# A change to a kernel

A Trainium2 kernel in Tile. Each change is traced through the code before it is run; then its result is given, and at the end why.

## The inputs

From the reference program:

~~~python
kernel_name = 'mk_seq_postln_d2_jaxref_r8_9fad40'
~~~

The reference program's inputs, by name, type and shape:

~~~text
L0_attn_x: float32 [32, 256, 128]
L0_attn_Wq: float32 [128, 128]
L0_attn_Wk: float32 [128, 128]
L0_attn_Wv: float32 [128, 128]
L0_attn_Wp: float32 [128, 128]
L0_attn_bp: float32 [128]
L0_attn_rel_embed: float32 [256, 128]
L0_ffn_router_w: float32 [128, 14]
L0_ffn_rms_w: float32 [14, 128]
L0_ffn_w1: float32 [14, 128, 256]
L0_ffn_w2: float32 [14, 256, 128]
L0_ffn_rms_w_s: float32 [2, 128]
L0_ffn_w1_s: float32 [2, 128, 256]
L0_ffn_w2_s: float32 [2, 256, 128]
L1_attn_ln1_g: float32 [128]
L1_attn_ln1_b: float32 [128]
L1_attn_Wk: float32 [128, 128]
L1_attn_Wv: float32 [128, 128]
L1_attn_Wr: float32 [128, 128]
L1_attn_Wo: float32 [128, 128]
L1_attn_time_decay: float32 [128]
L1_attn_time_first: float32 [128]
L1_attn_mix_k: float32 [128]
L1_attn_mix_v: float32 [128]
L1_attn_mix_r: float32 [128]
L1_attn_ln2_g: float32 [128]
L1_attn_ln2_b: float32 [128]
L1_attn_Wfk: float32 [128, 512]
L1_attn_Wfv: float32 [512, 128]
L1_attn_Wfr: float32 [128, 128]
L1_ffn_ln1_w: float32 [128]
L1_ffn_ln1_b: float32 [128]
L1_ffn_in_proj_w: float32 [384, 128]
L1_ffn_in_proj_b: float32 [384]
L1_ffn_out_proj_w: float32 [128, 128]
L1_ffn_out_proj_b: float32 [128]
L1_ffn_ln2_w: float32 [128]
L1_ffn_ln2_b: float32 [128]
L1_ffn_router_w: float32 [8, 128]
L1_ffn_w1: float32 [8, 128, 256]
L1_ffn_w2: float32 [8, 256, 128]
~~~

## The kernel

This version passes the check below. Parts that the changes do not touch are left out, as marked.

~~~python
import math
from contextlib import ExitStack
import concourse.bass as bass
import concourse.tile as tile
from concourse import mybir
from concourse.masks import make_identity
F32 = mybir.dt.float32
AF = mybir.ActivationFunctionType
ALU = mybir.AluOpType
AX = mybir.AxisListType
PSUM = bass.MemoryType.PSUM
P = 128
B, N, D, NH, HD = 32, 256, 128, 16, 8
OCT = 4
OB = 8
NT = 16
QS = 1.0 / math.sqrt(HD)
LN_EPS = 1e-5
def bc(ap, shape):
    return ap.to_broadcast(list(shape))
class Kernel:
    def __init__(self, ctx, tc, ins, out):
        self.ctx, self.tc, self.nc = ctx, tc, tc.nc
        self.ins, self.out = ins, out
        self.turn = 0
        self.cst = ctx.enter_context(tc.tile_pool(name="cst", bufs=1))
        self.small = ctx.enter_context(tc.tile_pool(name="small", bufs=2))
        self.constants()
        self.X = [
            self.cst.tile([P, NT, D], F32, tag=f"X{o}", name=f"X{o}") for o in range(OCT)
        ]
        self.load_x(0)
    def load_x(self, o):
        src = self.ins["L0_attn_x"][OB * o : OB * (o + 1)]
        self.nc.sync.dma_start(out=self.X[o], in_=src.rearrange("b (f p) c -> p (b f) c", p=P))
    def constants(self):
        nc, cst = self.nc, self.cst
        self.ident = cst.tile([P, P], F32, tag="ident", name="ident")
        make_identity(nc, self.ident)
        self.eps = {}
        for key, v in (("ln", LN_EPS), ("rms", 1.1920929e-07)):
            t = cst.tile([P, 1], F32, tag=f"eps_{key}", name=f"eps_{key}")
            nc.gpsimd.memset(t, v)
            self.eps[key] = t
        self.m16 = self.block_mask("m16", 16)
        self.m4 = self.block_mask("m4", 4)
    def block_mask(self, name, n):
# ... lines 48 to 51 left out
        nc.gpsimd.affine_select(
            out=t, in_=t, compare_op=ALU.is_ge, fill=0.0, base=0,
            pattern=[[-w, n]], channel_multiplier=1,
        )
        nc.gpsimd.affine_select(
            out=t, in_=t, compare_op=ALU.is_ge, fill=0.0, base=w - 1,
            pattern=[[w, n]], channel_multiplier=-1,
        )
        return t
    def causal(self, name, w, neg, tmp):
        nc = self.nc
        n = P // w
        m = tmp.tile([P, n, w], F32, tag="causal", name=f"{name}_m")
        nc.gpsimd.memset(m, neg)
        nc.gpsimd.affine_select(
            out=m, in_=m, compare_op=ALU.is_gt, fill=0.0, base=0,
            pattern=[[w, n], [1, w]], channel_multiplier=-1,
        )
        nc.gpsimd.affine_select(
            out=m, in_=m, compare_op=ALU.is_ge, fill=0.0, base=0,
            pattern=[[-w, n], [0, w]], channel_multiplier=1,
        )
        nc.gpsimd.affine_select(
            out=m, in_=m, compare_op=ALU.is_ge, fill=0.0, base=w - 1,
            pattern=[[w, n], [0, w]], channel_multiplier=-1,
        )
        t = self.cst.tile([P, w], F32, tag=name, name=name)
        nc.vector.tensor_reduce(t, m.rearrange("p r j -> p j r"), AX.X, ALU.add)
        return t
    def copy(self, out, in_):
        self.turn += 1
        if self.turn % 2:
            self.nc.scalar.copy(out, in_)
        else:
            self.nc.vector.tensor_copy(out, in_)
    def affine(self, out, in_, scale, bias):
        self.turn += 1
        if self.turn % 2:
            self.nc.scalar.activation(out, in_, AF.Identity, bias=bias, scale=scale)
        else:
            self.nc.vector.tensor_scalar(out, in_, scale, bias, ALU.mult, ALU.add)
    def col(self, name):
        ap = self.ins[name]
# ... lines 95 to 97 left out
    def row(self, name, pool=None):
        t = (pool or self.w).tile([P, D], F32, tag=f"r_{name}", name=f"r_{name}")
        self.nc.sync.dma_start(out=t, in_=self.ins[name].partition_broadcast(P))
        return t
    def mat(self, name, pool=None):
        ap = self.ins[name]
        t = (pool or self.w).tile(list(ap.shape), F32, tag=f"w_{name}", name=f"w_{name}")
        self.nc.sync.dma_start(out=t, in_=ap)
        return t
    def stat(self, tag, shape):
        return self.small.tile([P, *shape], F32, tag=tag, name=tag)
    def inv_std(self, total, eps, n):
        sd = self.stat("sd", [n])
        self.nc.scalar.activation(sd, total, AF.Sqrt, bias=self.eps[eps], scale=1.0 / D)
        r = self.stat("rstd", [n])
        self.nc.vector.reciprocal(r, sd)
        return r
    def square_sum(self, x, sq, n):
        self.nc.scalar.activation(sq, x, AF.Square)
        v = self.stat("vsum", [n])
        self.nc.vector.tensor_reduce(v, sq, AX.X, ALU.add)
        return v
    def normalize(self, out, x, sq, n):
        nc = self.nc
        shape = [P, n, D]
        s = self.stat("lnsum", [n])
        nc.vector.tensor_reduce(s, x, AX.X, ALU.add)
        m = self.stat("lnmean", [n])
        nc.vector.tensor_scalar(m, s, 1.0 / D, None, ALU.mult)
        nc.gpsimd.tensor_sub(out, x, bc(m.unsqueeze(2), shape))
        r = self.inv_std(self.square_sum(out, sq, n), "ln", n)
        nc.vector.tensor_tensor(out, out, bc(r.unsqueeze(2), shape), ALU.mult)
    def transposes(self, pool, tag, src, take):
        n = src.shape[1]
        for t0 in range(0, n, 4):
            k = min(4, n - t0)
            ps = pool.tile([P, 4, P], F32, tag=tag, name=f"tr_{tag}")
            for t in range(k):
                self.nc.tensor.transpose(ps[:, t, :], src[:, t0 + t, :], self.ident)
            take(t0, ps[:, :k, :])
    def softmax_small(self, out, logits, n, e):
        nc = self.nc
        shape = [P, n, e]
        m = self.stat("smm", [n])
        nc.vector.tensor_reduce(m, logits, AX.X, ALU.max)
        nc.vector.tensor_tensor(out, logits, bc(m.unsqueeze(2), shape), ALU.subtract)
        nc.scalar.activation(out, out, AF.Exp)
        s = self.stat("sms", [n])
        nc.vector.tensor_reduce(s, out, AX.X, ALU.add)
        r = self.stat("smr", [n])
        nc.vector.reciprocal(r, s)
        nc.vector.tensor_tensor(out, out, bc(r.unsqueeze(2), shape), ALU.mult)
    def top2(self, probs, irev, n, e):
        nc = self.nc
        shape = [P, n, e]
        ir = bc(irev.unsqueeze(1), shape)
        def first_max(p, tag):
            m = self.stat("t2m", [n])
            nc.vector.tensor_reduce(m, p, AX.X, ALU.max)
            c = self.stat("t2c", [n, e])
            nc.vector.tensor_tensor(c, p, bc(m.unsqueeze(2), shape), ALU.is_equal)
            nc.vector.tensor_tensor(c, c, ir, ALU.mult)
            f = self.stat("t2f", [n])
            nc.vector.tensor_reduce(f, c, AX.X, ALU.max)
            sel = self.stat(tag, [n, e])
            nc.vector.tensor_tensor(sel, ir, bc(f.unsqueeze(2), shape), ALU.is_equal)
            return sel
        s1 = first_max(probs, "t2s1")
        rest = self.stat("t2r", [n, e])
        nc.vector.scalar_tensor_tensor(rest, s1, -2.0, probs, ALU.mult, ALU.add)
        s2 = first_max(rest, "t2s2")
        nc.vector.tensor_tensor(s1, s1, s2, ALU.add)
        return s1
    def iota_rev(self, e):
        t = self.w.tile([P, e], F32, tag=f"irev{e}", name=f"irev{e}")
        self.nc.gpsimd.iota(
            t, pattern=[[-1, e]], base=e, channel_multiplier=0,
# ... lines 175 to 405 stand in the diff
        w, ins = self.w, self.ins
        self.rms = w.tile([P, 16], F32, tag="rms", name="rms")
        nc.sync.dma_start(out=self.rms[:, 0:14], in_=ins["rmsT"])
        nc.sync.dma_start(out=self.rms[:, 14:16], in_=ins["rmssT"])
        self.router0 = self.mat("L0_ffn_router_w")
        self.r_mats = {
            n: self.mat(f"L1_attn_{n}") for n in ("Wk", "Wv", "Wr", "Wo", "Wfk", "Wfr")
        }
        self.wfv = w.tile([P, 4, D], F32, tag="wfv", name="wfv")
        nc.sync.dma_start(
            out=self.wfv, in_=ins["L1_attn_Wfv"].rearrange("(k p) e -> p k e", p=P)
        )
        self.r_cols = {
            n: self.col(f"L1_attn_{n}")
            for n in (
                "ln1_g", "ln1_b", "ln2_g", "ln2_b", "time_decay", "time_first",
                "mix_k", "mix_v", "mix_r",
            )
        }
        self.f_cols = {n: self.col(f"L1_ffn_{n}") for n in ("ln1_w", "ln1_b", "ln2_w", "ln2_b")}
        self.f_bias = w.tile([P, 3], F32, tag="f_bias", name="f_bias")
        nc.sync.dma_start(
            out=self.f_bias, in_=ins["L1_ffn_in_proj_b"].rearrange("(k p) -> p k", p=P)
        )
        self.in_proj = self.mat("inT")
        self.out_proj = self.mat("outT")
        self.out_bias = self.row("L1_ffn_out_proj_b")
        self.router1 = self.mat("router1T")
    def experts(self, pools, xt, acc, gates, w1, w2, n_gated, n_plain, func):
        nc = self.nc
        ps_h, ps_y, work = pools
        def up(e):
            parts = []
            for c in range(2):
                ps = ps_h.tile([P, 512], F32, tag="h", name="ps_h")
                nc.tensor.matmul(
                    ps, w1[:, e, P * c : P * (c + 1)], xt, start=True, stop=True
                )
                a = work.tile([P, 512], F32, tag="hid", name="hid", bufs=6)
                nc.scalar.activation(a, ps, func)
                parts.append(a)
            return parts
        def down(e, parts):
            y = ps_y.tile([P, 4, D], F32, tag="y", name="ps_y")
            for t in range(4):
                for c in range(2):
                    nc.tensor.matmul(
                        y[:, t, :], parts[c][:, P * t : P * (t + 1)], w2[:, e, c, :],
                        start=(c == 0), stop=(c == 1),
                    )
            if e >= n_gated:
                nc.vector.tensor_tensor(acc, acc, y, ALU.add)
                return
            for t in range(4):
                nc.vector.scalar_tensor_tensor(
                    acc[:, t, :], y[:, t, :], gates[:, t, e : e + 1], acc[:, t, :],
                    ALU.mult, ALU.add,
                )
        last = None
        for e in range(n_gated + n_plain):
            parts = up(e)
            if last is not None:
                down(*last)
            last = (e, parts)
        down(*last)
    def moe0(self):
        nc, tc, ins = self.nc, self.tc, self.ins
        with ExitStack() as ctx:
            wp = ctx.enter_context(tc.tile_pool(name="m_w", bufs=1))
            work = ctx.enter_context(tc.tile_pool(name="m_2", bufs=2))
            ps_t = ctx.enter_context(tc.tile_pool(name="m_t", bufs=2, space=PSUM))
            ps_h = ctx.enter_context(tc.tile_pool(name="m_h", bufs=3, space=PSUM))
            ps_y = ctx.enter_context(tc.tile_pool(name="m_y", bufs=3, space=PSUM))
            w1 = wp.tile([P, 16, 256], F32, tag="w1", name="w1")
            w2 = wp.tile([P, 16, 2, D], F32, tag="w2", name="w2")
            for e in range(16):
                a, b = (
                    (ins["L0_ffn_w1"][e], ins["L0_ffn_w2"][e])
                    if e < 14
                    else (ins["L0_ffn_w1_s"][e - 14], ins["L0_ffn_w2_s"][e - 14])
# ... lines 486 to 490 left out
                nc.gpsimd.tensor_scalar(
                    w1[:, e, :], w1[:, e, :], self.rms[:, e : e + 1], None, ALU.mult
                )
            irev = self.iota_rev(14)
            def route(o):
                x = self.X[o]
                xh = work.tile([P, NT, D], F32, tag="xh", name="xh", bufs=1)
                ms = self.square_sum(x, xh, NT)
                r = self.inv_std(ms, "rms", NT)
                nc.gpsimd.tensor_mul(xh, x, bc(r.unsqueeze(2), [P, NT, D]))
                xt = work.tile([P, NT, P], F32, tag="xt", name="xt", bufs=1)
                xht = work.tile([P, NT, P], F32, tag="xht", name="xht")
                self.transposes(ps_t, "t", x, lambda t0, ps: self.copy(xt[:, t0 : t0 + 4], ps))
                lg = ps_t.tile([P, NT, 14], F32, tag="t", name="ps_lg")
                for t in range(NT):
                    nc.tensor.matmul(lg[:, t, :], xt[:, t, :], self.router0, start=True, stop=True)
                self.transposes(ps_t, "t", xh, lambda t0, ps: self.copy(xht[:, t0 : t0 + 4], ps))
                pr = work.tile([P, NT, 14], F32, tag="pr", name="pr")
                self.softmax_small(pr, lg, NT, 14)
                sel = self.top2(pr, irev, NT, 14)
                nc.vector.tensor_tensor(pr, pr, sel, ALU.mult)
                s = self.stat("gs", [NT])
                nc.vector.tensor_reduce(s, pr, AX.X, ALU.add)
                nc.vector.tensor_scalar(s, s, 1e-9, None, ALU.add)
                rg = self.stat("gr", [NT])
                nc.vector.reciprocal(rg, s)
                nc.vector.tensor_tensor(pr, pr, bc(rg.unsqueeze(2), [P, NT, 14]), ALU.mult)
                return xht, pr
            ahead = route(0)
            for o in range(OCT):
                x = self.X[o]
                xht, pr = ahead
                if o + 1 < OCT:
                    ahead = route(o + 1)
                for t0 in range(0, NT, 4):
                    self.experts(
                        (ps_h, ps_y, work),
                        xht[:, t0 : t0 + 4].rearrange("p t n -> p (t n)"),
                        x[:, t0 : t0 + 4], pr[:, t0 : t0 + 4], w1, w2, 14, 2, AF.Silu,
                    )
                sq = work.tile([P, NT, D], F32, tag="sq", name="sq")
                self.normalize(x, x, sq, NT)
    def rwkv(self):
        nc, tc = self.nc, self.tc
        UB, UT = 4, 8
        with ExitStack() as ctx:
            wp = ctx.enter_context(tc.tile_pool(name="r_w", bufs=1))
            two = ctx.enter_context(tc.tile_pool(name="r_2", bufs=2))
            ps_t = ctx.enter_context(tc.tile_pool(name="r_t", bufs=2, space=PSUM))
            ps_m = ctx.enter_context(tc.tile_pool(name="r_m", bufs=4, space=PSUM))
            ps_o = ctx.enter_context(tc.tile_pool(name="r_o", bufs=2, space=PSUM))
            c, m = self.r_cols, self.r_mats
            mixed = {}
            for n in ("k", "v", "r"):
                mix = c[f"mix_{n}"]
                w = m[f"W{n}"]
                rest = wp.tile([P, 1], F32, tag=f"rest_{n}", name=f"rest_{n}")
                nc.vector.tensor_scalar(rest, mix, -1.0, 1.0, ALU.mult, ALU.add)
                now = wp.tile([P, D], F32, tag=f"now_{n}", name=f"now_{n}")
                before = wp.tile([P, D], F32, tag=f"before_{n}", name=f"before_{n}")
                nc.vector.tensor_scalar(now, w, mix, None, ALU.mult)
                nc.vector.tensor_scalar(before, w, rest, None, ALU.mult)
                mixed[n] = (now, before)
            wfk = wp.tile([P, 4 * D], F32, tag="wfk", name="wfk")
            nc.vector.tensor_scalar(wfk, m["Wfk"], 0.5, None, ALU.mult)
            ed = wp.tile([P, 1], F32, tag="ed", name="ed")
            nc.scalar.activation(ed, c["time_decay"], AF.Exp)
            ew1 = wp.tile([P, 1], F32, tag="ew1", name="ew1")
            nc.scalar.activation(ew1, ed, AF.Exp, scale=-1.0)
            ew = wp.tile([P, N], F32, tag="ew", name="ew")
            nc.vector.tensor_copy(ew, bc(ew1, [P, N]))
            nt = {}
            for n in ("xn", "yn"):
                nt[n] = []
                for i in range(2):
                    t = wp.tile([P, UB, N + 1], F32, tag=f"{n}{i}", name=f"{n}{i}")
                    nc.gpsimd.memset(t[:, :, 0:1], 0.0)
                    nt[n].append(t)
            def normed(i, which, src, g, b):
                h = two.tile([P, UT, D], F32, tag="ln", name="ln_h")
                sq = two.tile([P, UT, D], F32, tag="sq", name="ln_sq")
                self.normalize(h, src, sq, UT)
                out = nt[which][i % 2]
                def put(t0, ps):
                    u = t0 // 2
                    self.affine(
                        out[:, u : u + 2, 1:],
                        ps.rearrange("p (b f) t -> p b (f t)", f=2), g, b,
                    )
# ... lines 580 to 634 left out
            def channel_mix(i, y):
# ... lines 636 to 673 left out
                sq = two.tile([P, UT, D], F32, tag="sq", name="ln_sq2")
# ... lines 675 to 681 left out
    def seq_attention(self):
        nc, tc, ins = self.nc, self.tc, self.ins
        S = 32
        GP = 16
        full = [P, GP, 4, S]
        keep = self.ctx.enter_context(tc.tile_pool(name="keep", bufs=1))
# ... lines 688 to 694 left out
        self.at = [keep.tile([P, P, S], F32, tag=f"at{hf}", name=f"at{hf}") for hf in range(2)]
        with ExitStack() as ctx:
            wp = ctx.enter_context(tc.tile_pool(name="s_w", bufs=1))
            two = ctx.enter_context(tc.tile_pool(name="s_2", bufs=2))
            ps_a = ctx.enter_context(tc.tile_pool(name="s_a", bufs=2, space=PSUM))
            ps_s = ctx.enter_context(tc.tile_pool(name="s_s", bufs=4, space=PSUM))
            ps_v = ctx.enter_context(tc.tile_pool(name="s_v", bufs=2, space=PSUM))
            mask = self.causal("mask32", S, -1e30, wp)
# ... lines 703 to 707 left out
            wv = self.in_proj[:, 2 * P : 3 * P]
            def normed(hf):
                ht = wp.tile([P, P, S], F32, tag="ht", name="ht")
                for o in range(OCT):
                    x = self.X[o].rearrange("p (b f) c -> p b f c", f=2)[:, :, hf, :]
                    h = two.tile([P, OB, D], F32, tag="lnh", name="lnh", bufs=1)
                    sq = two.tile([P, OB, D], F32, tag="lnsq", name="lnsq", bufs=1)
                    self.normalize(h, x, sq, OB)
                    def put(t0, ps, o=o):
                        s0 = OB * o + t0
                        self.affine(
                            ht[:, :, s0 : s0 + 4].rearrange("p n s -> p s n"),
                            ps, c["ln1_w"], c["ln1_b"],
                        )
                    self.transposes(ps_a, "a", h, put)
                return ht
            def project(ht, n0):
                qk = []
                for j in range(2):
                    ps = ps_a.tile([P, GP, S], F32, tag="a", name="ps_qk")
                    nc.tensor.matmul(
                        ps, self.in_proj[:, P * j : P * (j + 1)], ht[:, n0 : n0 + GP, :],
                        start=True, stop=True,
                    )
                    t = two.tile([P, GP, S], F32, tag=f"qk{j}", name=f"qk{j}")
                    nc.scalar.activation(t, ps, AF.Identity, bias=self.f_bias[:, j : j + 1])
                    qk.append(t)
                qt, kt = qk
                qm = two.tile(full, F32, tag="rep", name="qm", bufs=3)
                nc.gpsimd.tensor_mul(
                    qm, bc(qt.unsqueeze(2), full), bc(mq.unsqueeze(1).unsqueeze(3), full)
                )
                hr = two.tile(full, F32, tag="rep", name="hr", bufs=3)
                nc.gpsimd.tensor_copy(hr, bc(ht[:, n0 : n0 + GP, :].unsqueeze(2), full))
                return qm, kt, hr
            def probabilities(qm, kt, hr):
                sc = two.tile([P, 4, GP, S], F32, tag="sc", name="sc")
# ... lines 745 to 779 left out
                rc = two.tile([P, 4 * GP], F32, tag="rc", name="rc")
                nc.vector.reciprocal(rc, sm)
                nc.vector.tensor_tensor(scf, scf, bc(rc.unsqueeze(2), flat), ALU.mult)
                pt = two.tile([P, 4, GP, S], F32, tag="pt", name="pt")
# ... lines 784 to 787 left out
            def attend(hf, n0, pt, vm):
                av = ps_v.tile([P, GP, S], F32, tag="v", name="ps_av")
                for n in range(GP):
                    for hg in range(4):
                        nc.tensor.matmul(
                            av[32 * hg : 32 * hg + 32, n, :], vm[:, n, hg, :, :], pt[:, hg, n, :],
                            start=True, stop=True,
                        )
                nc.scalar.activation(
                    self.at[hf][:, n0 : n0 + GP, :], av, AF.Identity, bias=self.f_bias[:, 2:3]
                )
            for hf in range(2):
                ht = normed(hf)
                ahead, behind = project(ht, 0), None
                for n0 in range(0, P, GP):
                    here = ahead
                    if n0 + GP < P:
                        ahead = project(ht, n0 + GP)
                    here = probabilities(*here)
                    if behind is not None:
                        attend(hf, *behind)
                    behind = (n0, *here)
                attend(hf, *behind)
    def moe1(self):
        nc, tc = self.nc, self.tc
        with ExitStack() as ctx:
            two = ctx.enter_context(tc.tile_pool(name="l_2", bufs=2))
            ps_t = ctx.enter_context(tc.tile_pool(name="l_t", bufs=2, space=PSUM))
            ps_h = ctx.enter_context(tc.tile_pool(name="l_h", bufs=3, space=PSUM))
            ps_y = ctx.enter_context(tc.tile_pool(name="l_y", bufs=3, space=PSUM))
# ... lines 818 to 821 left out
            def route(o, hf):
# ... lines 823 to 834 left out
                sq = two.tile([P, OB, D], F32, tag="lnsq", name="lnsq2")
                self.normalize(h, z, sq, OB)
                h2 = two.tile([P, OB, P], F32, tag="h2", name="h2")
# ... lines 838 to 851 left out
            for i, (o, hf) in enumerate(units):
                z, h2, pr = ahead
# ... lines 854 to 862 left out
                sq = two.tile([P, OB, D], F32, tag="lnsq", name="lnsq3")
# ... lines 864 to 888 left out
def program(arrays, make=build):
    import concourse.bacc as bacc
    nc = bacc.Bacc("TRN2", target_bir_lowering=False, num_devices=1)
    ins = {
# ... lines 893 to 905 left out
~~~

## The check

Each version is built for the chip and then run in the instruction-level simulator with its race detector on. The run must end, and the outputs must be finite and agree with the reference within bounds. A version can fail by a data race, a semaphore race, a deadlock, NaN or inf, wrong values, a read of memory that it has not written, or a refusal by the build. The simulator fills memory that was never written with NaN and refuses most reads of bytes that still belong to an earlier tile. Tile gives a tile its slot at its first write; tiles of one tag take their slots in the order in which the code first writes them, while other ready work may be reordered; a deadlock over slots is found when the kernel is built.

## Change 1, to the kernel above

~~~diff
--- before.py
+++ after.py
@@ -175,231 +175,321 @@
             allow_small_or_imprecise_dtypes=True,
         )
         return t
-    PACKS = ((15, 14, 0), (13, 12, 3), (11, 10, 8), (9, 7, 6, 1), (5, 4, 2))
+    SPANS = ((15, 13, 1), (14, 12, 2, 0), (11, 9, 7), (10, 8, 6, 4), (5, 3))
     @staticmethod
     def p_off(g):
         return g * P if g < 8 else 8 * P + (g - 8) * 2 * P
     def rel_attention(self):
         nc, tc = self.nc, self.tc
+        U = OCT * NH
         with ExitStack() as ctx:
             wp = ctx.enter_context(tc.tile_pool(name="a_w", bufs=1))
             one = ctx.enter_context(tc.tile_pool(name="a_1", bufs=1))
             two = ctx.enter_context(tc.tile_pool(name="a_2", bufs=2))
-            ps_sc = ctx.enter_context(tc.tile_pool(name="a_sc", bufs=2, space=PSUM))
+            hbm = ctx.enter_context(
+                tc.tile_pool(name="a_d", bufs=2, space=bass.MemoryType.DRAM)
+            )
+            ps_sc = ctx.enter_context(tc.tile_pool(name="a_sc", bufs=1, space=PSUM))
             ps_g = ctx.enter_context(tc.tile_pool(name="a_g", bufs=2, space=PSUM))
             ps_av = ctx.enter_context(tc.tile_pool(name="a_av", bufs=1, space=PSUM))
+            ident = self.ident
+            wq, wk, wv, wo = (self.mat(n, wp) for n in ("WqT", "WkT", "WvT", "WpT"))
+            bp = self.row("L0_attn_bp", wp)
+            mask = wp.tile([P, N], F32, tag="mask", name="mask")
+            nc.gpsimd.memset(mask, 0.0)
             with tc.tile_pool(name="a_ld", bufs=1) as ld:
-                wq = self.mat("WqT", ld)
-                wk = self.mat("WkT", ld)
-                wqr = wp.tile([P, NH, 16, HD], F32, tag="wqr", name="wqr")
-                nc.vector.tensor_copy(
-                    wqr,
-                    bc(wq.rearrange("c (h d) -> c h d", d=HD).unsqueeze(2), [P, NH, 16, HD]),
-                )
-                wkp = wp.tile([P, NH // 2, 184], F32, tag="wkp", name="wkp")
-                nc.gpsimd.memset(wkp, 0.0)
-                wk4 = wk.rearrange("c (hp h2 d) -> c hp h2 d", h2=2, d=HD)
-                for h2 in range(2):
-                    nc.vector.tensor_copy(
-                        wkp[:, :, 56 + 64 * h2 : 64 + 64 * h2], wk4[:, :, h2, :]
-                    )
-                mask = self.causal("mask16", 16, -1e9 / QS, ld)
-            mb = wp.tile([P, OB], F32, tag="mb", name="mb")
-            nc.vector.tensor_tensor(mb, self.m16[:, 0:8], self.m16[:, 8:16], ALU.add)
-            wv = self.mat("WvT", wp)
-            bp = self.row("L0_attn_bp", wp)
-            wpp = wp.tile([P, 4, D], F32, tag="wpp", name="wpp")
-            nc.gpsimd.memset(wpp, 0.0)
-            src = self.ins["WpT"].rearrange("(hg h4 d) e -> h4 d hg e", h4=4, d=HD)
-            for h4 in range(4):
-                nc.sync.dma_start(out=wpp[32 * h4 : 32 * h4 + HD], in_=src[h4])
-            es = wp.tile([P, NH, N], F32, tag="es", name="es")
+                half = ld.tile([P, 2, OB, OB, 16], F32, tag="half", name="half")
+                nc.gpsimd.memset(half, 0.0)
+                nc.gpsimd.affine_select(
+                    out=half, in_=half, compare_op=ALU.is_ge, fill=-1e9 / QS, base=0,
+                    pattern=[[-56, 2], [-8, OB], [0, OB], [-1, 16]], channel_multiplier=1,
+                )
+                nc.gpsimd.affine_select(
+                    out=half, in_=half, compare_op=ALU.is_ge, fill=0.0, base=0,
+                    pattern=[[-64, 2], [-8, OB], [0, OB], [0, 16]], channel_multiplier=1,
+                )
+                nc.gpsimd.affine_select(
+                    out=half, in_=half, compare_op=ALU.is_ge, fill=0.0, base=7,
+                    pattern=[[64, 2], [8, OB], [0, OB], [0, 16]], channel_multiplier=-1,
+                )
+                nc.vector.tensor_reduce(
+                    mask[:, N - 16 :],
+                    half[:, :, :, 0, :].rearrange("p f b j -> p j f b"),
+                    AX.XY, ALU.add,
+                )
+            ke = [
+                wp.tile([P, 4, N + 8], F32, tag=f"ke{hg}", name=f"ke{hg}") for hg in range(4)
+            ]
             rel = self.ins["relT"].rearrange("(h d) r -> d h r", d=HD)
-            for i in range(16):
-                nc.scalar.dma_start(
-                    out=es[HD * i : HD * (i + 1)], in_=rel[:, :, 16 - i : 16 - i + N]
-                )
-            pw = 8 * P + 8 * 2 * P
-            pbuf = []
+            for hg in range(4):
+                for i in range(8):
+                    nc.scalar.dma_start(
+                        out=ke[hg][64 + HD * i : 64 + HD * (i + 1)],
+                        in_=rel[:, 4 * hg : 4 * hg + 4, 8 - i : 8 - i + N + 8],
+                    )
+            pbuf, qt, vbuf = [], [], []
             for i in range(2):
-                t = wp.tile([P, pw], F32, tag=f"pbuf{i}", name=f"pbuf{i}")
+                t = wp.tile([P, 2, 8 * N], F32, tag=f"qt{i}", name=f"qt{i}")
+                nc.vector.memset(t, 0.0)
+                qt.append(t)
+                t = wp.tile([P, NT, 9 * NH + 23], F32, tag=f"v{i}", name=f"v{i}")
+                nc.gpsimd.memset(t, 1.0)
+                vbuf.append(t)
+                t = wp.tile([P, 24 * P], F32, tag=f"pbuf{i}", name=f"pbuf{i}")
                 nc.gpsimd.memset(t, 0.0)
                 pbuf.append(t)
             for o in range(1, OCT):
                 self.load_x(o)
-            ident = self.ident
-            wqf = wqr.rearrange("c h r d -> c (h r d)")
+            scratch = {}
             def prepare(o):
-                xt = two.tile([P, OB, N + 1], F32, tag="xt", name="xt")
-                nc.gpsimd.memset(xt[:, :, 0:1], 0.0)
-                def put(t0, ps):
+                x = self.X[o]
+                qd, qpd, kd = (
+                    hbm.tile([P, OB * N], F32, tag=n, name=n) for n in ("qd", "qpd", "kd")
+                )
+                scratch[o] = tuple(
+                    t.rearrange("(h d) (b n) -> d h b n", d=HD, b=OB) for t in (qd, qpd, kd)
+                )
+                xt = one.tile([P, OB, N], F32, tag="xt", name="xt")
+                for t0 in range(0, NT, 4):
+                    ps = ps_g.tile([P, 4, P], F32, tag="g", name="ps_x")
+                    for t in range(4):
+                        nc.tensor.transpose(ps[:, t, :], x[:, t0 + t, :], ident)
                     b = t0 // 2
                     self.copy(
-                        xt[:, b : b + 2, 1:],
-                        ps.rearrange("p (b f) t -> p b (f t)", f=2),
-                    )
-                self.transposes(ps_g, "g", self.X[o], put)
-                kt = one.tile([P, NH // 2, N], F32, tag="kt", name="kt")
-                for hp in range(0, NH // 2, 2):
-                    ps = ps_g.tile([P, 2, N], F32, tag="g", name="ps_k")
-                    for u in range(2):
-                        for b in range(OB):
-                            nc.tensor.matmul(
-                                ps[:, u, :],
-                                wkp[:, hp + u, 56 - 8 * b : 184 - 8 * b],
-                                xt[:, b, 1:],
-                                start=(b == 0),
-                                stop=(b == OB - 1),
+                        xt[:, b : b + 2, :], ps.rearrange("p (b f) t -> p b (f t)", f=2)
+                    )
+                    yield
+                for w, dram in ((wq, qd), (wk, kd)):
+                    s = one.tile([P, OB, N], F32, tag="st", name="st", bufs=2)
+                    for b in range(0, OB, 2):
+                        ps = ps_g.tile([P, 2, N], F32, tag="g", name="ps_p")
+                        nc.tensor.matmul(ps, w, xt[:, b : b + 2, :], start=True, stop=True)
+                        if w is wq:
+                            self.copy(
+                                s[:, b : b + 2, :].rearrange("p b (i t) -> p b i t", i=8),
+                                ps.rearrange("p b (t i) -> p b i t", i=8),
                             )
-                    self.copy(kt[:, hp : hp + 2, :], ps)
-                v = one.tile([P, NT, D + 24], F32, tag="v", name="v")
-                nc.gpsimd.memset(v[:, :, D:], 0.0)
+                        else:
+                            self.copy(s[:, b : b + 2, :], ps)
+                        if b + 2 < OB:
+                            yield
+                    nc.sync.dma_start(out=dram, in_=s.rearrange("p b n -> p (b n)"))
+                    if w is wq:
+                        sp = one.tile([P, 8, OB, 32], F32, tag="st", name="sp", bufs=2)
+                        sv = s.rearrange("p b (i t) -> p i b t", i=8)
+                        nc.gpsimd.memset(sp[:, 0, :, 0:1], 0.0)
+                        nc.gpsimd.tensor_copy(sp[:, 0, :, 1:32], sv[:, 7, :, 0:31])
+                        nc.gpsimd.tensor_copy(sp[:, 1:8], sv[:, 0:7])
+                        nc.sync.dma_start(out=qpd, in_=sp.rearrange("p i b t -> p (i b t)"))
+                    yield
+                v = vbuf[o % 2]
                 for t0 in range(0, NT, 4):
                     ps = ps_g.tile([P, 4, D], F32, tag="g", name="ps_v")
                     for t in range(4):
                         b, f = divmod(t0 + t, 2)
                         nc.tensor.matmul(
-                            ps[:, t, :],
-                            xt[:, b, 1 + P * f : 1 + P * (f + 1)],
-                            wv,
-                            start=True,
-                            stop=True,
-                        )
-                    self.copy(v[:, t0 : t0 + 4, 0:D], ps)
-                return xt, kt, v
-            def queries(xt, h, shift, mask_view, tag):
-                parts = []
-                w0 = P * h + (64 if shift else 0)
-                for ck in range(4):
-                    ps = ps_g.tile([P, 4, OB, 16], F32, tag="g", name="ps_q")
-                    cols = xt[:, :, 64 * ck + shift : 64 * ck + shift + 64]
-                    nc.tensor.matmul(
-                        ps, wqf[:, w0 : w0 + P], cols.rearrange("c b (g i) -> c g b i", i=16),
-                        start=True, stop=True,
-                    )
-                    q = one.tile([P, 4, OB, 16], F32, tag=tag, name=tag, bufs=6)
-                    nc.vector.tensor_tensor(q, ps, mask_view, ALU.mult)
-                    parts.append(q.rearrange("p g b i -> p g (b i)"))
-                return parts
-            mask_a = bc(self.m16.unsqueeze(1).unsqueeze(1), [P, 4, OB, 16])
-            mask_b = bc(mb.unsqueeze(1).unsqueeze(3), [P, 4, OB, 16])
-            def scores(h, qa, qb, kt, sums):
-                hp, r0 = h // 2, 64 * (h % 2)
-                prob = pbuf[h % 2]
-                for pack in self.PACKS:
-                    sc = ps_sc.tile([P, 512], F32, tag="sc", name="sc")
-                    nm = two.tile([P, 4], F32, tag="nm", name="nm", bufs=4)
-                    off, spans = 0, []
-                    for g in pack:
+                            ps[:, t, :], xt[:, b, P * f : P * (f + 1)], wv,
+                            start=True, stop=True,
+                        )
+                    self.copy(
+                        v[:, t0 : t0 + 4, 0 : 9 * NH].rearrange("p t (h r) -> p t h r", r=9)[
+                            :, :, :, 0:HD
+                        ],
+                        ps.rearrange("p t (h d) -> p t h d", d=HD),
+                    )
+                    yield
+            def load_queries(o, hp):
+                q, qp, _ = scratch[o]
+                t = qt[hp % 2]
+                hs = slice(2 * hp, 2 * hp + 2)
+                tv = t.rearrange("p h (b i t) -> p h b i t", b=OB, i=8)
+                for r in range(8):
+                    nc.sync.dma_start(
+                        out=t[HD * r : HD * (r + 1), :, N * r : N * (r + 1)], in_=q[:, hs, r, :]
+                    )
+                    for h2 in range(2):
+                        nc.sync.dma_start(
+                            out=tv[64 + HD * r : 64 + HD * (r + 1), h2, :, r, :],
+                            in_=qp[:, 2 * hp + h2, r, :].rearrange("d (b t) -> d b t", t=32),
+                        )
+            def load_keys(o, hg):
+                k = scratch[o][2]
+                for b in range(OB):
+                    nc.sync.dma_start(
+                        out=ke[hg][HD * b : HD * (b + 1), :, 0:N],
+                        in_=k[:, 4 * hg : 4 * hg + 4, b, :],
+                    )
+            class Scores:
+                pass
+            def begin(u):
+                s = Scores()
+                s.o, s.h = divmod(u, NH)
+                s.bank = [
+                    ps_sc.tile([P, 512], F32, tag=f"sc{i}", name=f"sc{i}") for i in range(5)
+                ]
+                s.at, s.seen = {}, set()
+                for i, gs in enumerate(self.SPANS):
+                    off = 0
+                    for g in gs:
+                        s.at[g] = (i, off)
+                        off += 16 * (g + 1)
+                s.nb = two.tile([P, 16], F32, tag="nb", name="nb", bufs=3)
+                s.prob = pbuf[u % 2]
+                return s
+            def term(s, rows, g, f):
+                i, off = s.at[g]
+                w = 16 * (g + 1)
+                t = 2 * g + f
+                r = slice(64 * rows, 64 * rows + 64)
+                lhs = qt[(s.h // 2) % 2][r, s.h % 2].rearrange("p (m t) -> p m t", t=32)[:, :, t]
+                first = 248 - 8 * t if rows else 0
+                rhs = ke[s.h // 4][r, s.h % 4, first : first + w]
+                key = (i, f)
+                done = (rows, g, f)
+                nc.tensor.matmul(
+                    s.bank[i][64 * f : 64 * f + 64, off : off + w], lhs, rhs,
+                    start=key not in s.seen,
+                    stop=(1 - rows, g, f) in s.seen,
+                    skip_group_check=True,
+                )
+                s.seen.add(key)
+                s.seen.add(done)
+            def sweep(s, upper, lower):
+                up = [g for i in upper for g in self.SPANS[i]]
+                lo = [g for i in lower for g in self.SPANS[i]]
+                for k in range(max(len(up), len(lo))):
+                    for f in range(2):
+                        if k < len(up):
+                            term(s, 0, up[k], f)
+                        if k < len(lo):
+                            term(s, 1, lo[k], f)
+            def soften(s, banks):
+                for i in banks:
+                    for g in self.SPANS[i]:
+                        off = s.at[g][1]
                         w = 16 * (g + 1)
-                        spans.append((g, off, w))
-                        out = sc[:, off : off + w]
-                        nc.tensor.matmul(
-                            out, qb[g // 4][r0 : r0 + 64, g % 4, :],
-                            kt[r0 : r0 + 64, hp, 0:w], start=True, stop=False,
-                        )
-                        nc.tensor.matmul(
-                            out, qa[g // 4][:, g % 4, :],
-                            es[:, h, 240 - 16 * g : 256], start=False, stop=False,
-                        )
-                        nc.tensor.matmul(
-                            sc[:, off + w - 16 : off + w], ident, mask,
-                            start=False, stop=True,
-                        )
-                        off += w
-                    for n, (g, at, w) in enumerate(spans):
-                        nc.vector.tensor_reduce(
-                            nm[:, n : n + 1], sc[:, at : at + w], AX.X, ALU.max, negate=True
-                        )
-                    nb = two.tile([P, 4], F32, tag="nb", name="nb", bufs=4)
-                    k = len(spans)
-                    nc.vector.tensor_scalar(nb[:, :k], nm[:, :k], QS, None, ALU.mult)
-                    for n, (g, at, w) in enumerate(spans):
+                        sc = s.bank[i][:, off : off + w]
+                        nb = s.nb[:, g : g + 1]
+                        nc.vector.tensor_tensor_reduce(
+                            out=sc, in0=sc, in1=mask[:, N - w : N], scale=-QS, scalar=3e38,
+                            op0=ALU.add, op1=ALU.min, accum_out=nb,
+                        )
                         nc.scalar.activation(
-                            prob[:, self.p_off(g) : self.p_off(g) + w],
-                            sc[:, at : at + w],
-                            AF.Exp,
-                            bias=nb[:, n : n + 1],
-                            scale=QS,
-                            accum_out=sums[:, g, h % 4 : h % 4 + 1],
-                        )
-            def attend(h, v, av):
-                prob = pbuf[h % 2]
-                pt = two.tile([P, 24, P], F32, tag="pt", name="pt")
-                for s0 in range(0, 24, 4):
-                    ps = ps_g.tile([P, 4, P], F32, tag="g", name="ps_p")
-                    for s in range(4):
-                        g, jb = (s0 + s, 0) if s0 + s < 16 else (s0 + s - 8, 1)
+                            s.prob[:, self.p_off(g) : self.p_off(g) + w], sc, AF.Exp,
+                            bias=nb, scale=-1.0,
+                        )
+            def turn(s, groups):
+                for s0 in groups:
+                    ps = ps_g.tile([P, 4, P], F32, tag="g", name="ps_t")
+                    for k in range(4):
+                        g, jb = (s0 + k, 0) if s0 + k < 16 else (s0 + k - 8, 1)
                         at = self.p_off(g) + P * jb
-                        nc.tensor.transpose(ps[:, s, :], prob[:, at : at + P], ident)
-                    self.copy(pt[:, s0 : s0 + 4, :], ps)
-                ptv = pt.rearrange("p s (b i) -> p s b i", i=16)
-                r = 32 * (h % 4)
-                for b in range(OB):
+                        nc.tensor.transpose(ps[:, k, :], s.prob[:, at : at + P], ident)
+                    self.copy(s.pt[:, s0 : s0 + 4, :], ps)
+            def attend(s):
+                v = vbuf[s.o % 2]
+                ptv = s.pt.rearrange("p s (f b i) -> p (s f) b i", f=2, b=OB)
+                av = ps_av.tile([P, 2, N], F32, tag="av", name="av")
+                for bh in range(2):
                     for f in range(2):
-                        nc.tensor.matmul(
-                            av[r : r + 32, b, P * f :],
-                            v[:, 2 * b + f, HD * h : HD * h + 32],
-                            ptv[:, 16 * f : 16 * f + (16 if f == 0 else 8), b, :],
-                            start=(f == 0),
-                            stop=(f == 1),
-                        )
-            def project(o, hg, av, sums):
-                rs = two.tile([P, 16, 4], F32, tag="rs", name="rs")
-                nc.vector.reciprocal(rs, sums)
-                rb = one.tile([P, 16, 4, 32], F32, tag="scr", name="rb", bufs=2)
-                nc.gpsimd.tensor_copy(rb, bc(rs.unsqueeze(3), [P, 16, 4, 32]))
-                rt = one.tile([P, 16, OB, 16], F32, tag="scr", name="rt", bufs=2)
-                for g0 in range(0, 16, 4):
-                    ps = ps_g.tile([P, 4, OB, 16], F32, tag="g", name="ps_r")
-                    for g in range(4):
-                        nc.tensor.matmul(
-                            ps[:, g], rb[:, g0 + g, :, :], ident, start=True, stop=True
-                        )
-                    self.copy(rt[:, g0 : g0 + 4], ps)
-                ot = one.tile([P, OB, N], F32, tag="ot", name="ot")
-                for b in range(0, OB, 2):
-                    nc.vector.tensor_tensor(
-                        ot[:, b : b + 2].rearrange("p b (g i) -> p b g i", i=16),
-                        av[:, b : b + 2].rearrange("p b (g i) -> p b g i", i=16),
-                        rt[:, :, b : b + 2, :].rearrange("p g b i -> p b g i"),
-                        ALU.mult,
-                    )
+                        for bl in range(4):
+                            b = 4 * bh + bl
+                            nc.tensor.matmul(
+                                av[32 * bl : 32 * bl + 32, bh, P * f :],
+                                v[:, 2 * b + f, 9 * s.h : 9 * s.h + 32],
+                                ptv[:, 32 * f : (32 if f == 0 else 48), b, :],
+                                start=(f == 0), stop=(f == 1),
+                            )
+                s.av = two.tile([P, 4, P], F32, tag="avs", name="avs")
+                self.copy(s.av, av.rearrange("p b (f t) -> p (b f) t", f=2))
+            outs = {}
+            def combine(s):
+                if s.h == 0:
+                    outs[s.o] = two.tile([P, NT, D], F32, tag="o", name="o")
+                ps = ps_g.tile([P, 4, P], F32, tag="g", name="ps_c")
+                for k in range(4):
+                    nc.tensor.transpose(ps[:, k, :], s.av[:, k, :], ident)
+                pv = ps.rearrange("p k (b r) -> p (k b) r", r=32)
+                rc = two.tile([P, NT], F32, tag="rc", name="rc")
+                nc.vector.reciprocal(rc, pv[:, :, HD])
+                nc.vector.tensor_tensor(
+                    outs[s.o][:, :, HD * s.h : HD * (s.h + 1)], pv[:, :, 0:HD],
+                    bc(rc.unsqueeze(2), [P, NT, HD]), ALU.mult,
+                )
+            def project(o):
                 x = self.X[o]
-                for t0 in range(0, NT, 4):
-                    ps = ps_g.tile([P, 4, D], F32, tag="g", name="ps_o")
-                    for t in range(4):
-                        b, f = divmod(t0 + t, 2)
-                        nc.tensor.matmul(
-                            ps[:, t, :], ot[:, b, P * f : P * (f + 1)], wpp[:, hg, :],
-                            start=True, stop=True,
-                        )
-                    nc.vector.tensor_tensor(x[:, t0 : t0 + 4], x[:, t0 : t0 + 4], ps, ALU.add)
-            for o in range(OCT):
-                xt, kt, v = prepare(o)
-                av = behind = None
-                for h in range(NH + 1):
-                    here = None
-                    if h < NH:
-                        if h % 4 == 0:
-                            sums = two.tile([P, 16, 4], F32, tag="sums", name="sums")
-                        if h % 2 == 0:
-                            qb = queries(xt, h, 1, mask_b, "qb")
-                        qa = queries(xt, h, 0, mask_a, "qa")
-                        scores(h, qa, qb, kt, sums)
-                        here = (h, sums)
-                    if behind is not None:
-                        done, its_sums = behind
-                        if done % 4 == 0:
-                            av = ps_av.tile([P, OB, N], F32, tag="av", name="av")
-                        attend(done, v, av)
-                        if done % 4 == 3:
-                            project(o, done // 4, av, its_sums)
-                    behind = here
-                x = self.X[o]
+                xv = x.rearrange("p (a b f) c -> p a f b c", a=2, f=2)
                 nc.gpsimd.tensor_add(x, x, bc(bp.unsqueeze(1), [P, NT, D]))
-                sq = one.tile([P, NT, D], F32, tag="scr", name="sq", bufs=2)
+                for k in range(4):
+                    ps = ps_g.tile([P, 4, P], F32, tag="g", name="ps_o")
+                    for b in range(4):
+                        nc.tensor.transpose(ps[:, b, :], outs[o][:, 4 * k + b, :], ident)
+                    ot = two.tile([P, 4, P], F32, tag="ot", name="ot")
+                    self.copy(ot, ps)
+                    yield
+                    ps = ps_g.tile([P, 4, D], F32, tag="g", name="ps_w")
+                    for b in range(4):
+                        nc.tensor.matmul(ps[:, b, :], ot[:, b, :], wo, start=True, stop=True)
+                    xk = xv[:, k // 2, k % 2]
+                    nc.vector.tensor_tensor(xk, xk, ps, ALU.add)
+                    yield
+                sq = one.tile([P, NT, D], F32, tag="st", name="sq", bufs=2)
                 self.normalize(x, x, sq, NT)
+                yield
+            for _ in prepare(0):
+                pass
+            for hg in range(4):
+                load_keys(0, hg)
+            load_queries(0, 0)
+            load_queries(0, 1)
+            work = []
+            def background(n):
+                while n > 0 and work:
+                    try:
+                        next(work[0])
+                        n -= 1
+                    except StopIteration:
+                        work.pop(0)
+            one_back = two_back = None
+            with tc.manual_schedule(engines={mybir.EngineType.PE}):
+                for u in range(U + 2):
+                    s = begin(u) if u < U else None
+                    prev = one_back
+                    if prev is not None:
+                        prev.pt = one.tile([P, 24, P], F32, tag="pt", name="pt")
+                    if s is not None:
+                        sweep(s, (0,), (1,))
+                    if prev is not None:
+                        turn(prev, (12, 20))
+                    if s is not None:
+                        sweep(s, (1,), (0,))
+                        soften(s, (0, 1))
+                        sweep(s, (2, 4), (3,))
+                    if prev is not None:
+                        turn(prev, (8, 16, 4, 0))
+                    if s is not None:
+                        sweep(s, (3,), (2, 4))
+                        soften(s, (2, 3, 4))
+                    if prev is not None:
+                        attend(prev)
+                    if two_back is not None:
+                        combine(two_back)
+                        if two_back.h == NH - 1:
+                            work.append(project(two_back.o))
+                    if s is not None:
+                        if s.h == 1 and s.o + 1 < OCT:
+                            work.append(prepare(s.o + 1))
+                        background(2)
+                        o1, hp = s.o, s.h // 2 + 2
+                        if hp >= NH // 2:
+                            o1, hp = o1 + 1, hp - NH // 2
+                        if s.h % 2 == 1 and o1 < OCT:
+                            load_queries(o1, hp)
+                        if s.o + 1 < OCT and s.h >= 13:
+                            for hg in {13: (0, 1), 14: (2,), 15: (3,)}[s.h]:
+                                load_keys(s.o + 1, hg)
+                    one_back, two_back = s, prev
+                background(1000)
     def load_weights(self):
         nc = self.nc
         self.w = self.ctx.enter_context(self.tc.tile_pool(name="w", bufs=1))
~~~

### Trace

1. Hunks in diff order.
- `PACKS` becomes `SPANS`, five groups of g, one PSUM bank each.
- Pools: DRAM pool `a_d` (bufs 2) added; `a_sc` goes to bufs 1 with tags `sc0`..`sc4`; `av` shrinks to [P,2,N].
- Weights `wq, wk, wv, wo` are loaded plain; `mask` becomes [P,N], built from `half`.
- `ke[hg]` [P,4,264]: rel table in rows 64:128, keys in rows 0:64; new `qt`, `vbuf`, `pbuf`.
- `prepare` becomes a generator and writes q, shifted q and k through DRAM.
- `load_queries`, `load_keys`, `begin`, `term`, `sweep`, `soften`, `turn`, `attend`, `combine`, `project` replace the old helpers.
- The main loop runs u = 0..65 under `manual_schedule` on PE, with background generators.

2. PSUM space. `sc0..4` 5 banks, `g` 2 banks, `av` 512 fp32 = 1 bank: 8 of 8. Span widths: 256+224+32 = 512; 240+208+48+16 = 512; 192+160+128 = 480; 176+144+112+80 = 512; 96+64 = 160. All fit.

3. SBUF space per partition, in KiB. cst: X 32, ident and small items about 1. wp: four weights 2, bp 0.5, mask 1, ke 4×4.125 = 16.5, qt 32, v 2×10.44 = 20.9, pbuf 24: about 97. one: xt 8, st 16, pt 12: 36. two: avs 4, o 16, ot 4, nb and rc under 1: 25. `ld` 8. Total about 199 plus the `small` stats, against about 208. Whether `load_weights` opens pool `w` before this phase is in lines left out.

4. Layouts. Query n = 8t+i. `s` holds [b][i][t]. `qt` rows 8r+d get batch r in columns 256r.., so column m = 8b+i, t; block-diagonal over b, zeros from the memset. `ke` rows 8b+d hold batch b's keys. `sp[i]` = `sv[i-1]`, and `sp[0][t]` = `sv[7][t-1]`, so it is query n−1, zero at n=0. `qpd` is [i][b][t], so the view's "b" is i, and `tv[.., h2, :, r, :]` places it at i = r. These agree. Output partition is 64f+8b+i, query 16g+8f+i.

5. Rel index. New: `ke[.., i, c]` = rel[8−i+c], c = 248−8t+j, giving 256−n+j. Old: `es[i,c]` = rel[16−i+c], c = 240−16g+j, also 256−n+j. Largest c: g=15, f=0: first 8, w 256, end 264, in range; source end 272 equals the old 16+256. In the old code `qa` has shift 0 on `xt` with a zero column in front, so the previous token meets the rel table, as `qp` does now.

6. Mask. p = 64F+8B+i. Selects two and three keep only block f=F, b=B. Select one tests p−56f−8b−j = 8F+i−j ≥ 0, filling where j > 8F+i. The reduce leaves one block; columns 0:240 are zero from the memset. `soften` writes −QS·(s+mask), takes the minimum as `nb`, and Exp with scale −1 gives exp(QS·(s−max)); masked entries become exp(−1e9).

7. Accumulation flags. The Trainium skill, "PSUM — Partial Sum Buffer", states that a first matmul clears the bits of the bank on the quadrants it writes, and later ones overwrite where clear. `key = (i, f)` gives `start` once per bank and 64-partition half. Bank 0: g=15 rows 0 starts; g=13 and g=1 overwrite in disjoint columns; the second sweep with rows 1 adds. Bank 1 starts with rows 1. The sums are right if the matmuls are ordered.

8. Row tiles sharing a bank. `term` uses operands at partitions 0:64 for rows 0 and 64:128 for rows 1: two row tiles. The same page of the Trainium skill states that different row tiles cannot write one bank at the same time and software must synchronise them. Within a sweep the two tiles hit different banks. Does the handover between sweeps have a wait?
- `sweep(s,(0,),(1,))`, k=2: rows 0, bank 0, g=1; k=3: rows 1, bank 1, g=0, f=0,1.
- Next comes `turn(prev,(12,20))`, only `if prev is not None`.
- `sweep(s,(1,),(0,))` opens with rows 0 into bank 1 (g=14, f=0), then rows 1 into bank 0.
At u=0 `prev` is None, so rows 1 into bank 1 (g=0, f=0, then f=1) is followed at once by rows 0 into bank 1, f=0, the same quadrants two instructions later. Both write tile `sc1`, both on PE, and between two PE instructions Tile supplies queue order only. No semaphore stands between them. The same holds for (2,4)/(3): the first sweep ends on rows 0 into bank 4, and the next has rows 1 into bank 2 and later bank 4, while bank 3 changes from rows 1 to rows 0.

9. For u ≥ 1 full-array transposes sit between the sweeps. The Trainium skill, "TensorE: Matmul & The Clock Gate", states that matmuls start and end in program order but tiles in different row groups run concurrently. The transposes wait on the exp of `prev`, not on the score matmuls, so they separate in time without a completion wait. At u=0 even that is absent. The passing code also mixed a 64-row matmul with a full-row one in one bank; two disjoint row tiles within one score tile are new.

10. `turn` and `attend`. `pt` slot s<16 is keys 0:128, slots 16..23 keys 128:256 for g 8..15; free index (f b i). `ptv[:, 0:32]` gives 256 queries in order; `32:48` gives 128 for `P*f:`. In `attend`, bh=1 restarts quadrant bl after bh=0's group has closed; data stay. `v` columns 9h..9h+32 end at 167; column 9h+8 is the 1.0 for the sum. `combine` reads rows 0:8 and 8, index (bh f bl); `project` maps k to `xv[:, k//2, k%2]`. Consistent.

11. Reload timing. `prepare` has 16 yields, run from h=1 at two per step, done by h=8; first use is `load_queries(o+1,0)` at h=13. `qt[hp%2]` is reloaded after the odd head's sweeps. `ke[3]` reloads after h=15. `vbuf[(o+1)%2]` is written from h=7, after the last `attend` of o−1. `project(o-1)` is queued at h=1 ahead of `prepare`: 9 yields more, 25 in all, two per step from h=1: done at h=13 (26 calls) before the loads. The `kd` DMA comes at yield 21 overall. Correct, narrowly; `scratch[o+1]` exists by h=5.

12. Slots. Tag `st`: sq, s, sp, s(k) each release after their DMA or reduce. `pt` bufs 1 is freed by `attend` of the previous step. No cycle shows.

13. Weighing. Indices, masks and flags trace correctly. The remaining fault is the unsynchronised handover of a bank between row tiles 0 and 64, met at u=0 between the first two sweeps. Legality of `tensor_tensor_reduce` in place on PSUM and of `manual_schedule` is not settled by the printed lines. The forecast is a PSUM bank conflict, with a pass as the next most likely result.

Verdict before the run: it fails with a data race (chance of passing: 40 in 100).

### Result

The version failed with a data race.

~~~text
PsumBankConflict: PSUM bank conflict (core 0): PE WRITE(sc1_346) and the earlier PE WRITE(sc1_346) both use PSUM bank 1, partitions 0-31, and nothing orders them: the earlier instruction is PE instruction #53 and engine PE is only synchronized with PE instructions through #32. PSUM collision: two Tensor Engine matmuls from different row tiles (stationary operands at SBUF partitions 64 and 0, tiling mode 64x64) write the same PSUM bank quadrant (partitions 0-63 and 0-63) without ordering. The PE array runs different row tiles of one tiling mode concurrently; on trn2 this is NRT error 1004 (PSUM_COLLISION) at 4 or more fp32 columns per matmul and silently wrong sums at 1-2 columns.
Prior Instruction I-363 :  PE Matmult out=[dt.float32@sc1_346_set+496:[[512, 64], [1, 16]]] in=[dt.float32@ke0_127_set+67832:[[1056, 64], [1, 16]], dt.float32@qt0_163_set+262144:[[4096, 64], [32, 64]]] start_tensor_calc=False stop_tensor_calc=False tile_size=(64, 64) tile_position=(64, 0) 
Current Instruction I-365 :  PE Matmult out=[dt.float32@sc1_346_set:[[512, 64], [1, 240]]] in=[dt.float32@ke0_127_set:[[1056, 64], [1, 240]], dt.float32@qt0_163_set+28:[[4096, 64], [32, 64]]] start_tensor_calc=False stop_tensor_calc=True tile_size=(64, 64) tile_position=(0, 0) 
~~~

## Trying a fix

Step 8 found this fault. Instruction #53 (I-363) is rows 1, g=0, f=0 into `sc1` at column 496; I-365 is rows 0, g=14, f=0 into the same bank at `tile_position=(0, 0)`, while PE is synchronized only through #32. A completion wait is missing before `sweep(s, (1,), (0,))` and `sweep(s, (3,), (2, 4))`.

~~~diff
--- before.py
+++ after.py
@@ -364,4 +364,10 @@
                         if k < len(lo):
                             term(s, 1, lo[k], f)
+            def fence():
+                ps = ps_g.tile([P, 4, P], F32, tag="g", name="ps_f")
+                nc.tensor.matmul(ps[:, 0, 0:8], ident, ident[:, 0:8], start=True, stop=True)
+                seen = two.tile([P, 8], F32, tag="fence", name="fence")
+                nc.vector.tensor_copy(seen, ps[:, 0, 0:8])
+                nc.tensor.matmul(ps[:, 0, 0:8], ident, seen, start=True, stop=True)
             def soften(s, banks):
                 for i in banks:
@@ -463,4 +469,5 @@
                         turn(prev, (12, 20))
                     if s is not None:
+                        fence()
                         sweep(s, (1,), (0,))
                         soften(s, (0, 1))
@@ -469,4 +476,5 @@
                         turn(prev, (8, 16, 4, 0))
                     if s is not None:
+                        fence()
                         sweep(s, (3,), (2, 4))
                         soften(s, (2, 3, 4))
~~~

The first fence matmul follows the sweep in PE order, VectorE waits for it, and the second waits for the copy, so PE is synchronized past every earlier score matmul. All five banks change row tile only after a fence, at every u. The `g` tag keeps its two banks, and `fence` takes under 1 KiB. A slot deadlock is unlikely; the larger risk is a second fault in the later, never simulated part. Chance of passing: 77 in 100.

The patched version passed the check.

The pass confirms the cause: each fence gives PE a real completion wait, so the patch cures the fault (not run on a chip). For u ≥ 1 the second `fence()` adds order that the `g` slots already gave; neither call was tested alone. Across steps, bank 0 ends on rows 1 and reopens on rows 0 after the second `fence()` and also after its slot release.

## Why change 1 failed

The deciding rule is in the message and in the Trainium skill, "PSUM — Partial Sum Buffer", which agree: two row tiles of one tiling mode may not write one bank quadrant unsynchronised.

Before the change, each `sc` tile served one head, so its 64-row matmuls all used one `r0`; the others were full-row. `r0` changed only from head to head, so a bank passed between disjoint row tiles only from one `sc` tile to a later one in the same slot, after the slot release, which waits for the earlier tile's matmuls and readers.

A chip would be harmed: the skill gives error 1004 at 4 or more columns, and these matmuls write 16 and 240 (not run).

The trace in hindsight. The forecast was right. Step 8 decided it and named the exact pair.

Step 9, "without a completion wait", is false for the second handover at u ≥ 1: `turn(prev, (8, 16, 4, 0))` takes four `g` tiles through two slots, so the third waits for the copy out of the first, whose transposes follow the sweep in PE order. It likely holds for `(12, 20)`, which takes only two tiles (not run without the fence).

Step 11, "written from h=7", is true only for o=0; for o ≥ 1 the write comes at call 22, h=11.

Step 1 lists `pbuf` as new. The passing kernel already had it, with the same 24 × 128 columns.

Step 3 rested on left-out lines. The build succeeded, which settles the space doubt and the builder's acceptance of `tensor_tensor_reduce` and `manual_schedule` in step 13. The pass of the patched version bears out the values that steps 4 to 7 and 10 traced.

To carry over. When matmuls of different row tiles of one tiling mode (here with operands at partitions 0:64 and 64:128) write one PSUM bank quadrant, check every handover, the first loop trip included, for a wait that covers the earlier matmul's completion or an explicit drain. PE queue order alone does not give one.
